# A change to a kernel

A Trainium2 kernel in raw Bass. Each change is traced through the code before it is run; then its result is given, and at the end why.

## The inputs

From the reference program:

~~~python
kernel_name = 'mk_xattn_ffn_d2_seqx_r8_992da3'
~~~

The reference program's inputs, by name, type and shape:

~~~text
x: float32 [128, 64, 128]
ctx_1024: float32 [128, 64, 128]
itok_BxS2_0_2047: int32 [128, 64]
mask_SxS2_bk1: bool [64, 64]
mask_BxS2_bf0: bool [128, 64]
L0_xattn_Wq: float32 [128, 128]
L0_xattn_bq: float32 [128]
L0_xattn_Wk: float32 [128, 128]
L0_xattn_bk: float32 [128]
L0_xattn_Wv: float32 [128, 128]
L0_xattn_bv: float32 [128]
L0_xattn_Wo: float32 [128, 128]
L0_xattn_bo: float32 [128]
L0_ffn_Wg: float32 [128, 8]
L0_ffn_W1: float32 [8, 128, 512]
L0_ffn_W2: float32 [8, 512, 128]
L1_xattn_Wq: float32 [128, 128]
L1_xattn_bq: float32 [128]
L1_xattn_Wk: float32 [128, 128]
L1_xattn_bk: float32 [128]
L1_xattn_Wv: float32 [128, 128]
L1_xattn_bv: float32 [128]
L1_xattn_Wo: float32 [128, 128]
L1_xattn_bo: float32 [128]
L1_ffn_W_fc: float32 [512, 128]
L1_ffn_W_proj: float32 [128, 512]
~~~

## The kernel

This version passes the check below. Parts that the changes do not touch are left out, as marked.

~~~python
from contextlib import ExitStack
import concourse.bass as bass
from concourse import mybir
ALU = mybir.AluOpType
ACT = mybir.ActivationFunctionType
AX = mybir.AxisListType
F32 = mybir.dt.float32
BF16 = mybir.dt.bfloat16
U8 = mybir.dt.uint8
U32 = mybir.dt.uint32
P = 128
BATCH, SEQ, DIM = 128, 64, 128
HEADS, HEAD = 16, 8
TOKENS = BATCH * SEQ
TILES = 4
CHUNK = TILES * P
CHUNKS = TOKENS // CHUNK
HALVES = 2 * TILES
HH = HEADS // 2
PAIRS = HEADS // 2
VW = 2 * (HEAD + 1)
EXPERTS, FF = 8, 512
FC = FF // P
SCALE = HEAD ** -0.5
EPS = 1e-5
MASKED = -3.0e38
TOP = 2
ROWS = 256
HALF_ROWS = ROWS // P
BLOCKS = (TOP * TOKENS + EXPERTS * (ROWS - 1)) // ROWS
REGION = TOKENS + ROWS
SPARE = EXPERTS * REGION
# ... lines 33 to 38 stand in the diff
    with ctx:
        def sb(name, shape, dt=F32):
            return ctx.enter_context(nc.sbuf_tensor(name, shape, dt))
        def sem(name):
            return ctx.enter_context(nc.semaphore(name))
        bank = [ctx.enter_context(nc.psum_tensor(f"bank{i}", [P, 512], F32)) for i in range(8)]
        x = sb("x", [P, CHUNKS * TILES, DIM])
        ident = sb("ident", [P, P])
        identb = sb("identb", [P, P], BF16)
        head_mask = sb("head_mask", [P, HH])
        lower = sb("lower", [P, EXPERTS, EXPERTS])
        before = sb("before", [P, P])
        beforeb = sb("beforeb", [P, P], BF16)
        onesb = sb("onesb", [P, P], BF16)
        region = sb("region", [P, EXPERTS])
        starts = sb("starts", [P, REGION // ROWS])
        block_no = sb("block_no", [P, 1])
        expert_no = sb("expert_no", [P, EXPERTS])
# ... lines 57 to 91 left out
        rows_room = sb("rows_room", [P, RING * TILES, DIM])
        routed = [rows_room[:, i * TILES:(i + 1) * TILES, :] for i in range(RING)]
        y_in = [rows_room[:, i * TOP * TILES:(i + 1) * TOP * TILES, :] for i in range(2)]
        routedT = sb("routedT", [P, CHUNK])
        logits = sb("logits", [P, TILES, EXPERTS])
        above = sb("above", [P, TILES, EXPERTS, EXPERTS])
        equal = sb("equal", [P, TILES, EXPERTS, EXPERTS])
        rank = sb("rank", [P, TILES, EXPERTS])
        chosen = sb("chosen", [P, TOP, TILES, EXPERTS])
        selected = sb("selected", [P, TILES, EXPERTS], BF16)
        seen = sb("seen", [P, EXPERTS], BF16)
        tile_sum = sb("tile_sum", [P, EXPERTS])
        place = sb("place", [P, TILES, EXPERTS])
        picked = sb("picked", [P, TOP, TILES, EXPERTS])
        picked_exp = sb("picked_exp", [P, TOP, TILES, EXPERTS])
        top = sb("top", [P, TILES])
        gsum = sb("gsum", [P, TILES])
        ssum = sb("ssum", [P, TILES])
        gexp = sb("gexp", [P, TILES, EXPERTS])
        top_exp = sb("top_exp", [P, TOP, TILES])
        row = sb("row", [P, TOP, TILES])
        to_row = sb("to_row", [P, TOP, TILES], U32)
        rows_to = sb("rows_to", [P, TOP, TILES], U32)
        row_of = sb("row_of", [P, CHUNKS, TOP * TILES])
        result_row = sb("result_row", [P, CHUNKS, TOP * TILES], U32)
        moved = sb("moved", [P, EXPERTS])
        moved_by = sb("moved_by", [P, CHUNKS, TOP * TILES])
        weight_of = sb("weight_of", [P, CHUNKS, TOP * TILES])
# ... lines 120 to 139 left out
        rows_now = [sb(f"rows_now{i}", [P, TOP * TILES], U32) for i in range(2)]
# ... lines 141 to 150 left out
        s_first = sem("s_first")
        s_const = sem("s_const")
# ... lines 153 to 161 left out
            for name in ("ctx_in0", "ctx_in1", "ctx_turned", "x_turned", "k_made", "q_made", "v_made", "scores",
                         "turned", "pv", "o_turned", "wo", "ctx_evac", "x_evac", "k_evac", "k_ready", "q_ready",
                         "exp", "o_evac", "stats", "rstd", "xhat", "x_bias", "sub", "o_norm", "v_ready", "residual", "bias"):
                A[l][name] = sem(f"s{l}_{name}")
        R = {n: sem(f"sr_{n}") for n in ("stats", "rstd", "xhat", "x_turned", "x_evac", "gate", "dist", "gexp",
                                         "logits", "selected", "place", "placed", "rows", "rows_taken", "scattered", "seen", "counts",
                                         "tails", "zeroed", "spare", "info", "turned_info", "table", "result_rows")}
        E = {n: sem(f"se_{n}") for n in ("in0", "in1", "turned", "evac", "w1", "w2", "hidden", "relu", "y", "out",
                                         "stored0", "stored1", "gathered0", "gathered1", "added")}
        F = {n: sem(f"sf_{n}") for n in ("stats", "rstd", "xhat", "spikes", "count",  "x_turned", "x_evac", "hidden", "relu", "square", "y", "y_evac",
                                         "out")}
        block = ctx.enter_context(nc.Block())
        def tiles_of(t, c):
            return [t[:, bass.ds(c * TILES + j, 1), :].rearrange("p a d -> p (a d)") for j in range(TILES)]
        def chunk_of(t, c):
            return t[:, bass.ds(c * TILES, TILES), :]
        N_FIRST = 16 * (2 + 4 + 4 + 1 + 1)
        N_CONST = 16 * (4 + 4 + 1 + 1 + 4 + 11)
# ... lines 180 to 194 stand in the diff
                for i, n in enumerate(("bq", "bk")):
                    for b in range(2):
                        const(b_qk[l][64 * b:64 * b + 64, i, :], d[f"{n}{l}"].rearrange("(g p) -> p g", g=2),
                              allow_slow_non_contiguous=True)
                const(b_v[l][:, :], d[f"bv{l}"].rearrange("(p a) -> p a", a=1))
                const(b_o[l][:, :], d[f"bo{l}"].rearrange("(a d) -> a d", a=1).broadcast_to([P, DIM]))
            sp.dma_start(ctx_in[1][:, :, :], ctx_d[:, TILES:2 * TILES, :]).then_inc(A[0]["ctx_in1"], 16)
            for b in range(2):
                const(attn_words[64 * b:64 * b + 64, :], d["attn_mask"])
                m = d["pad_mask"].rearrange("(a n b) k -> a b n k", a=1, b=2)[:, b, :, :]
                const(pad_words[64 * b:64 * b + 64, :, :], m.broadcast_to([64, CHUNKS * TILES, SEQ // 4]))
            const(lower[:, :, :], d["lower"])
            const(before[:, :], d["before"])
            const(region[:, :], d["region"])
            const(starts[:, :], d["starts"])
            const(block_no[:, :], d["block_no"])
            const(expert_no[:, :], d["expert_no"])
            const(w_gate[:, :], d["Wg"])
# ... lines 213 to 217 left out
            with sp.Fori(0, CHUNKS // 2 - 1) as i:
                for p in range(2):
                    c = 2 * i + p
                    sp.wait_ge(s_x[p], 16 * (i + 1))
                    sp.dma_start(chunk_of(x, c + 2), chunk_of(x_d, c + 2)).then_inc(s_x[p], 16)
                    sp.wait_ge(A[0]["ctx_turned"], c + 1)
                    sp.dma_start(ctx_in[p][:, :, :], chunk_of(ctx_d, c + 2)).then_inc(A[0][f"ctx_in{p}"], 16)
            sp.wait_ge(s_setup, 1)
            no_tokens = zeros[:, :].rearrange("p (a d) -> p a d", a=1).broadcast_to([P, HALF_ROWS, DIM])
            sp.dma_start(by_expert[SPARE:SPARE + ROWS, :].rearrange("(n p) d -> p n d", p=P), no_tokens)\
              .then_inc(R["spare"], 16)
            free = [sp.alloc_register(f"free{e}") for e in range(EXPERTS)]
            sp.wait_ge(R["tails"], 1)
            sp.load(free, first_free[0:1, 0:EXPERTS])
            for e in range(EXPERTS):
                at = sp.snap(free[e], min_val=e * REGION, max_val=e * REGION + TOKENS)
                sp.dma_start(by_expert[bass.ds(at, ROWS), :].rearrange("(n p) d -> p n d", p=P), no_tokens)\
                  .then_inc(R["zeroed"], 16)
            sp.wait_ge(R["scattered"], 16 * TOP * TILES * CHUNKS)
            sp.wait_ge(R["zeroed"], 16 * EXPERTS)
            sp.wait_ge(R["spare"], 16)
            sp.wait_ge(R["table"], 1)
            rows = [sp.alloc_register(f"load_row{i}") for i in range(2)]
            def load_block(p, r, turned):
                if turned is not None:
                    sp.wait_ge(E["turned"], turned)
                at = sp.snap(r, min_val=0, max_val=SPARE)
                sp.dma_start(x_in[p][:, :, :], by_expert[bass.ds(at, ROWS), :].rearrange("(n p) d -> p n d", p=P))\
                  .then_inc(E[f"in{p}"], 16)
            sp.load(rows, block_row[0:1, 0:2])
            for p in range(2):
                load_block(p, rows[p], None)
            with sp.Fori(0, BLOCKS // 2 - 1) as i:
                sp.load(rows, block_row[0:1, bass.ds(2 * i + 2, 2)])
                for p in range(2):
                    load_block(p, rows[p], 2 * i + p + 1)
            sp.load(rows, block_row[0:1, BLOCKS - 1:BLOCKS + 1])
            load_block(0, rows[0], BLOCKS - 2)
            sp.wait_ge(A[0]["ctx_turned"], CHUNKS)
            for p in range(2):
                sp.dma_start(ctx_in[p][:, :, :], chunk_of(ctx_d, p)).then_inc(A[1][f"ctx_in{p}"], 16)
            with sp.Fori(0, CHUNKS // 2 - 1) as i:
                for p in range(2):
                    sp.wait_ge(A[1]["ctx_turned"], 2 * i + p + 1)
                    sp.dma_start(ctx_in[p][:, :, :], chunk_of(ctx_d, 2 * i + p + 2)).then_inc(A[1][f"ctx_in{p}"], 16)
            with sp.Fori(0, CHUNKS // 2) as i:
                for p in range(2):
                    sp.wait_ge(F["out"], 2 * i + p + 1)
                    sp.dma_start(chunk_of(out_d, 2 * i + p), result[p][:, :, :]).then_inc(s_out[p], 16)
            for p in range(2):
                sp.wait_ge(s_out[p], 16 * (CHUNKS // 2))
        @block.vector
        def _(dve):
# ... lines 271 to 275 left out
            dve.memset(seen[:, :], 0.0).then_inc(R["seen"], 1)
# ... lines 277 to 280 left out
            dve.wait_ge(s_first, N_FIRST)
            dve.tensor_copy(identb[:, :], ident[:, :]).then_inc(s_setup, 1)
            def make_masks():
                dve.wait_ge(s_const, N_CONST)
                am = attn_words[:, :].bitcast(U8).rearrange("p (a k) -> p a k", a=1)
                for c in range(0, CHUNKS * TILES, CHUNKS):
                    part = slice(c, c + CHUNKS)
                    dve.tensor_tensor(mask_add[:, part, :], pad_words[:, part, :].bitcast(U8),
                                      am.broadcast_to([P, CHUNKS, SEQ]), ALU.max)
                dve.drain()
                dve.tensor_scalar(mask_add[:, :, :], mask_add[:, :, :], MASKED, None, ALU.mult)\
                   .then_inc(s_setup, 1)
            def add_expert(c, slot, p, i):
                if slot == 0:
                    dve.wait_ge(E[f"gathered{p}"], 16 * TOP * TILES * (i + 1))
                for j, t in enumerate(tiles_of(x, c)):
                    k = slot * TILES + j
                    w = weight_of[:, bass.ds(c, 1), k:k + 1].rearrange("p a b -> p (a b)")
                    last = dve.scalar_tensor_tensor(out=t, in0=y_in[p][:, k, :], scalar=w, in1=t,
                                                    op0=ALU.mult, op1=ALU.add)
                if slot == TOP - 1:
                    last.then_inc(E["added"], 1)
            def take_stats(c, n=0):
                for j, t in enumerate(tiles_of(x, c)):
                    dve.bn_stats(stats[n][:, j, :], t)
            def mean_var(done, n=0):
                for j in range(TILES):
                    last = dve.bn_aggr(meanvar[n][:, j, :], stats[n][:, j, :])
                last.then_inc(done, 1)
            full = [P, TILES, EXPERTS, EXPERTS]
# ... lines 311 to 370 stand in the diff
                    dve.wait_ge(s["scores"], HALVES * c + u + 1)
                    dve.tensor_reduce(row_max[u % 2][:, :], bank[u % 2][:, :].rearrange("p (h k) -> p h k", h=HH),
                                      AX.X, ALU.max)
                def mask_top(u):
                    if l == 1:
                        dve.tensor_scalar(row_max[u % 2][:, :], row_max[u % 2][:, :], 4.0, 0.25, ALU.mult, ALU.mult)
                        dve.drain()
                def shift(u):
                    m = row_max[u % 2][:, :].rearrange("p (h a) -> p h a", a=1).broadcast_to([P, HH, SEQ])
                    dve.tensor_tensor(shifted[u % 2][:, :, :], bank[u % 2][:, :].rearrange("p (h k) -> p h k", h=HH),
                                      m, ALU.subtract).then_inc(s["sub"], 1)
                def mask_k(c, p, heads):
                    dve.wait_ge(s["k_evac"], c + 1)
                    for h in heads:
                        last = dve.tensor_scalar(k_masked[p][:, :, h, :], kT[:, :, :], head_mask[:, h:h + 1], None,
                                                 ALU.mult)
                    if heads[-1] == HH - 1:
                        last.then_inc(s["k_ready"], 1)
                outputs = bank[4][:, 0:PAIRS * 2 * VW].rearrange("p (h b r d) -> p h b r d", h=PAIRS, b=2, r=2)
                r = rsum[:, :].rearrange("p (h r) -> p h r", r=2)
                def invert_sums(c, j):
                    dve.wait_ge(s["pv"], TILES * c + j + 1)
                    dve.reciprocal(r, outputs[:, :, 0, :, HEAD])
                def normalise():
                    for b in range(2):
                        q = slice(64 * b, 64 * b + 64)
                        last = dve.tensor_tensor(
                            o_norm[q, :].rearrange("p (h r d) -> p h r d", h=PAIRS, r=2),
                            outputs[q, :, b, :, 0:HEAD],
                            r[q, :, :].rearrange("p h (r a) -> p h r a", a=1).broadcast_to([64, PAIRS, 2, HEAD]),
                            ALU.mult)
                    last.then_inc(s["o_norm"], 1)
                def residual(c, p):
                    dve.wait_ge(s["wo"], c + 1)
                    dve.wait_ge(s["x_bias"], c + 1)
                    dve.tensor_tensor(chunk_of(x, c), bank[7][:, :].rearrange("p (j d) -> p j d", j=TILES),
# ... lines 407 to 416 stand in the diff
                            invert_sums(c - 1, 3)
                        if u == 4:
                            invert_sums(c, 0)
                        if u == 6:
                            invert_sums(c, 1)
                        dve.drain()
                        mask_top(u)
                        shift(u)
                        if before is not None:
                            normalise()
                        if u == 2 and not first:
                            residual(c - 1, 1 - p)
                        if u == 0 and not last:
                            if l == 0:
                                dve.wait_ge(s_x[1 - p], 16 * i)
                            take_stats(c + 1)
# ... lines 433 to 441 stand in the diff
                            mean_var(R["stats"], 1)
# ... lines 443 to 449 stand in the diff
                            mask_k(c + 1, 1 - p, (range(4, 6), range(6, 7), range(7, 8))[u - 3])
                    invert_sums(c, 2)
# ... lines 452 to 460 stand in the diff
                    dve.wait_ge(s_x[0], 16)
                for c in range(2):
                    if l == 1:
                        add_expert(c, 0, c, 0)
                        dve.drain()
                        add_expert(c, 1, c, 0)
                        dve.drain()
                    if c == 0:
                        take_stats(0)
                        dve.drain()
                        mean_var(s["stats"])
                mask_k(0, 0, range(HH // 2, HH))
                if l == 0:
                    for c in range(3):
                        if c == 2:
                            dve.wait_ge(s_const, N_CONST)
                            dve.tensor_copy(beforeb[:, :], before[:, :]).then_inc(s_setup, 1)
                        chunk(c, (c + 1) // 2 + 1, c % 2, c == 0, False, None, c)
                    with dve.Fori(0, LOOPS) as i:
                        for q in range(RING):
                            chunk(RING * i + 3 + q, 2 * i + 3 + q // 2, (3 + q) % 2, False, False, None, 3)
                    chunk(CHUNKS - 1, 0, 1, False, True, None, 3)
                else:
                    chunk(0, 1, 0, True, False, 1, 0)
                    with dve.Fori(0, CHUNKS // 2 - 2) as i:
                        for p in range(2):
                            chunk(2 * i + 1 + p, i + 2, 1 - p, False, False, i + 1 + p, 0)
                    chunk(CHUNKS - 3, CHUNKS // 2, 1, False, False, CHUNKS // 2 - 1, 0)
                    chunk(CHUNKS - 2, CHUNKS // 2, 0, False, False, None, 0)
                    chunk(CHUNKS - 1, 0, 1, False, True, None, 0)
                invert_sums(CHUNKS - 1, 3)
                dve.drain()
                normalise()
                residual(CHUNKS - 1, 1)
                dve.drain()
            attention(0)
            dve.drain()
            take_stats(CHUNKS - 1, 1)
# ... lines 499 to 509 stand in the diff
            dve.tensor_copy(counts[:, :], bank[5][:, 0:EXPERTS])
            dve.drain()
            n = REGION // ROWS
            dve.tensor_tensor(started[:, :, :], starts[:, :].rearrange("p (a n) -> p a n", a=1)
                              .broadcast_to([P, EXPERTS, n]), each(counts, n), ALU.is_lt)
            dve.tensor_tensor(first_free[:, :], counts[0:1, :], region[0:1, :], ALU.add).then_inc(R["tails"], 1)
            dve.drain()
            dve.tensor_reduce(nblocks[:, :], started[:, :, :], AX.X, ALU.add)
            dve.drain()
            n_others = nblocks[:, :].rearrange("p (a e) -> p a e", a=1).broadcast_to([P, EXPERTS, EXPERTS])
            dve.tensor_tensor(earlier[:, :, :], lower[:, :, :], n_others, ALU.mult)
            dve.drain()
            dve.tensor_reduce(first_block[:, :], earlier[:, :, :], AX.X, ALU.add)
            dve.drain()
            dve.tensor_scalar(within[:, :], first_block[:, :], -1.0, block_no[:, 0:1], ALU.mult, ALU.add)
            dve.drain()
            dve.tensor_tensor(active_in[:, :], within[:, :], nblocks[:, :], ALU.is_lt)
            dve.scalar_tensor_tensor(out=candidate[:, :], in0=within[:, :], scalar=float(ROWS), in1=region[:, :],
                                     op0=ALU.mult, op1=ALU.add)
            dve.drain()
            dve.scalar_tensor_tensor(out=active[:, :], in0=within[:, :], scalar=0.0, in1=active_in[:, :],
                                     op0=ALU.is_ge, op1=ALU.mult)
            dve.drain()
            dve.tensor_tensor(candidate[:, :], candidate[:, :], active[:, :], ALU.mult)
            dve.tensor_tensor(active_in[:, :], expert_no[:, :], active[:, :], ALU.mult)
            dve.tensor_reduce(block_info[:, 2:3], active[:, :], AX.X, ALU.add)
            dve.drain()
            dve.tensor_reduce(block_info[:, 0:1], candidate[:, :], AX.X, ALU.add)
            dve.tensor_reduce(block_info[:, 1:2], active_in[:, :], AX.X, ALU.add)
            dve.drain()
            dve.tensor_scalar(block_info[:, 2:3], block_info[:, 2:3], 0.5, float(SPARE), ALU.is_lt, ALU.mult)
            dve.drain()
            dve.tensor_tensor(block_info[:, 0:1], block_info[:, 0:1], block_info[:, 2:3], ALU.add)\
# ... lines 543 to 547 left out
            dve.tensor_scalar(moved[:, :], nblocks[:, :], -float(ROWS), float(REGION), ALU.mult, ALU.add)
            dve.drain()
            for e in reversed(range(1, EXPERTS)):
                dve.tensor_scalar(moved_by[:, :, :], row_of[:, :, :], float(e * REGION), moved[:, e - 1:e],
                                  ALU.is_ge, ALU.mult)
                dve.drain()
                dve.tensor_tensor(row_of[:, :, :], row_of[:, :, :], moved_by[:, :, :], ALU.subtract)
                dve.drain()
            dve.tensor_copy(result_row[:, :, :], row_of[:, :, :]).then_inc(R["result_rows"], 1)
            make_masks()
            experts_now = [dve.alloc_register(f"expert{i}") for i in range(3)]
            def lay_weights(b, p, r, k, free):
# ... lines 560 to 562 left out
                dve.tensor_copy(w_now[p][:, k, :], w12[:, k:k + 1, bass.ds(e, 1), :].rearrange("p k a f -> p (k a f)"))\
# ... lines 564 to 575 left out
            with dve.Fori(1, BLOCKS // 2) as i:
                dve.load(experts_now, block_expert[0:1, bass.ds(2 * i, 3)])
# ... lines 578 to 586 left out
            def spiking(c, p, last):
                dve.wait_ge(F["y_evac"], c + 1)
                for t in range(STEPS - 1):
                    dve.scalar_tensor_tensor(out=mem[:, :], in0=neg[t][:, :], scalar=-BETA, in1=y_sb[p][:, :],
                                             op0=ALU.mult, op1=ALU.add)
# ... lines 592 to 594 left out
                    dve.scalar_tensor_tensor(out=neg[t + 1][:, :], in0=neg[t][:, :], scalar=-THRESHOLD,
                                             in1=mem[:, :], op0=ALU.is_lt, op1=ALU.subtract)
                    if t == STEPS - 2 and not last:
                        dve.wait_ge(F["xhat"], c + 4)
                    dve.tensor_scalar(spikes[p][:, t, :], neg[t][:, :], -THRESHOLD, None, ALU.is_lt)
# ... lines 600 to 604 left out
                dve.tensor_scalar(spikes[p][:, STEPS - 1, :], neg[STEPS - 1][:, :], -THRESHOLD, None, ALU.is_lt)\
                   .then_inc(F["spikes"], 1)
            def finish(c, p, stored):
# ... lines 608 to 610 left out
                dve.scalar_tensor_tensor(out=result[p][:, :, :],
                                         in0=bank[5][:, :].rearrange("p (j d) -> p j d", j=TILES),
                                         scalar=1.0 / STEPS, in1=chunk_of(x, c), op0=ALU.mult, op1=ALU.add)\
# ... lines 614 to 640 left out
        def _(pool):
            pool.memset(power[:, :], -0.5)
            pool.memset(eps[:, :], EPS).then_inc(R["rows_taken"], 1)
            pool.drain()
            def layer_norm(c, s, n=0):
                pool.wait_ge(s["stats"], c + 1)
                pool.tensor_tensor(var[:, :], meanvar[n][:, :, 1], eps[:, :], ALU.add)
                pool.drain()
                pool.tensor_tensor(rstd[n][:, :], var[:, :], power[:, :], ALU.pow)
                pool.drain()
                pool.tensor_tensor(square[:, :], rstd[n][:, :], rstd[n][:, :], ALU.mult)
                pool.drain()
                pool.tensor_tensor(square[:, :], square[:, :], var[:, :], ALU.mult)
                pool.drain()
                pool.tensor_scalar(square[:, :], square[:, :], -0.5, 1.5, ALU.mult, ALU.add)
                pool.drain()
                pool.tensor_tensor(rstd[n][:, :], rstd[n][:, :], square[:, :], ALU.mult)
                pool.drain()
# ... lines 659 to 665 stand in the diff
                    .then_inc(R["rows_taken"], 1)
                pool.drain()
                for k in range(TOP):
# ... lines 669 to 675 stand in the diff
                    layer_norm(c, s)
                    if not first:
                        pool.wait_ge(s["residual"], c - 1)
                    bo = b_o[l][:, :].rearrange("p (a d) -> p a d", a=1).broadcast_to([P, TILES, DIM])
                    pool.tensor_tensor(x_bias[p][:, :, :], chunk_of(x, c), bo, ALU.add).then_inc(s["x_bias"], 1)
                    if l == 0 and q is None and c >= 2 or q is not None:
                        if q is not None or c > 2:
                            pool.wait_ge(R["xhat"], c - 2)
                        layer_norm(c - 2, R, 1)
                    if q is not None:
                        scatter(c - RING, q)
                    if l == 1 and ahead:
                        gather(c + 2, p, False)
                if l == 1:
                    gather(0, 0, True)
                pool.wait_ge(s["bias"], 2)
                chunk(0, 0, True, False)
                if l == 1:
                    gather(1, 1, True)
                    gather(2, 0, False)
                chunk(1, 1, True, True)
                if l == 0:
                    for c in range(2, RING):
                        chunk(c, c % 2, False, False)
                    with pool.Fori(1, CHUNKS // RING) as i:
                        for q in range(RING):
                            chunk(RING * i + q, q % 2, False, False, q)
                    return
                with pool.Fori(1, CHUNKS // 2 - 1) as i:
                    for p in range(2):
                        chunk(2 * i + p, p, False, True)
                for p in range(2):
                    chunk(CHUNKS - 2 + p, p, False, False)
            attention(0)
            pool.wait_ge(R["xhat"], CHUNKS - 2)
            layer_norm(CHUNKS - 2, R, 1)
            scatter(CHUNKS - 4, (CHUNKS - 4) % RING)
# ... lines 713 to 719 stand in the diff
                rows = result_row[:, bass.ds(c, 1), :].rearrange("p a k -> p (a k)")
                pool.tensor_tensor(rows_now[p][:, :], rows, zeros[:, 0:TOP * TILES].bitcast(U32), ALU.add)
                pool.drain()
                for k in range(TOP * TILES):
                    pool.indirect_dma_start(y_in[p][:, k, :], None, results[:, :], bass.IndirectOffsetOnAxis(
                        ap=rows_now[p][:, k:k + 1], axis=0)).then_inc(E[f"gathered{p}"], 16)
            pool.wait_ge(R["result_rows"], 1)
            pool.wait_ge(E["stored0"], 16 * (BLOCKS // 2 + 1))
            pool.wait_ge(E["stored1"], 16 * (BLOCKS // 2))
            attention(1)
            with pool.Fori(0, CHUNKS) as c:
                layer_norm(c, F)
        @block.scalar
        def _(act):
            def copy(dst, src):
                return act.activation(dst, src, ACT.Copy)
            def norm(c, s, n=0, dst=None, tiles=range(TILES)):
                if tiles[0] == 0:
                    act.wait_ge(s_first, N_FIRST)
                    act.wait_ge(s["rstd"], c + 1)
                t = tiles_of(x, c)
                for j in tiles:
                    last = act.activation((xhat if dst is None else dst)[:, j, :], t[j], ACT.Identity,
# ... lines 743 to 748 left out
            def gate_exp(c):
                act.wait_ge(R["dist"], c + 1)
                act.activation(gexp[:, :, :], gexp[:, :, :], ACT.Exp).then_inc(R["gexp"], 1)
            act.wait_ge(s_first, N_FIRST)
            act.wait_ge(s_setup, 1)
            def attention(l):
# ... lines 755 to 801 left out
                def chunk(c, p, first, last, back=0, q=None):
                    exponent(c, 0)
                    if back >= 2:
                        norm(c - 2, R, 1, routed[(q - 2) % RING], range(2, TILES))
# ... lines 806 to 810 left out
                    if back >= 2:
# ... lines 812 to 834 left out
                    if back >= 2:
                        gate_exp(c - 2)
                    if back >= 1:
                        norm(c - 1, R, 1, routed[(q - 1) % RING], range(0, 2))
# ... lines 839 to 845 left out
                if l == 0:
                    for c in range(3):
                        chunk(c, c % 2, c == 0, False, c, c % RING)
                    with act.Fori(0, LOOPS) as i:
                        for q in range(RING):
                            chunk(RING * i + 3 + q, (3 + q) % 2, False, False, 3, (3 + q) % RING)
                    chunk(CHUNKS - 1, 1, False, True, 3, (CHUNKS - 1) % RING)
# ... lines 853 to 863 left out
            def relu(dst, n, s, slot):
                act.wait_ge(s["hidden"], n + 1)
                act.activation(dst, bank[slot][:, :], ACT.Relu).then_inc(s["relu"], 1)
            norm(CHUNKS - 2, R, 1, routed[(CHUNKS - 2) % RING], range(2, TILES))
            take_routed(CHUNKS - 2)
            norm(CHUNKS - 1, R, 1, routed[(CHUNKS - 1) % RING])
# ... lines 870 to 886 left out
            def store_result(b, p):
                act.wait_ge(E["out"], b + 1)
                act.dma_start(results[bass.ds(b * ROWS, ROWS), :].rearrange("(n p) d -> p n d", p=P), y_out[p][:, :, :])\
# ... lines 890 to 935 left out
        def _(pe):
            pe.wait_ge(s_first, N_FIRST)
            pe.wait_ge(s_setup, 1)
            def turn(dst, src, done):
                for j in range(TILES):
                    last = pe.transpose(dst[:, j * P:(j + 1) * P], src[:, j, :], ident[:, :])
# ... lines 942 to 946 left out
            def gate(c, chunks):
# ... lines 948 to 952 left out
                last.then_inc(R["gate"], 1)
            def count_before(c):
                pe.wait_ge(R["seen"], c + 1)
                pe.wait_ge(R["selected"], c + 1)
                out = bank[5][:, 0:TILES * EXPERTS].rearrange("p (j e) -> p j e", j=TILES)
                pe.matmul(out, beforeb[:, :], selected[:, :, :], start=True, stop=False)
                for j in range(TILES - 1):
                    pe.matmul(out[:, j + 1:TILES, :], onesb[:, :],
                              selected[:, j:j + 1, :].broadcast_to([P, TILES - 1 - j, EXPERTS]), start=False, stop=False)
                pe.matmul(out, onesb[:, :], seen[:, :].rearrange("p (a e) -> p a e", a=1)
                          .broadcast_to([P, TILES, EXPERTS]), start=False, stop=True).then_inc(R["place"], 1)
            def attention(l):
# ... lines 965 to 969 left out
                def project(dst, w, src, done):
                    v = src[:, :].rearrange("c (j b t) -> c j b t", j=TILES, b=2)
                    for g in range(2):
                        for b in range(2):
                            last = pe.matmul(dst[64 * b:64 * b + 64, g * 256:(g + 1) * 256]
# ... lines 975 to 995 left out
                def scores(c, p, u):
# ... lines 997 to 1000 left out
                    if l == 1:
                        m = mask_add[:, bass.ds(c * TILES + j, 1), :].broadcast_to([P, HH, SEQ])
# ... lines 1003 to 1037 left out
                def chunk(c, i, p, first, last, back=0, q=None):
                    if back >= 3:
                        pe.wait_ge(s["q_ready"], c + 1)
                        count_before(c - 3)
                    for u in range(HALVES):
# ... lines 1043 to 1045 left out
                        if u == 1:
# ... lines 1047 to 1050 left out
                            if back >= 3:
                                pe.wait_ge(R["placed"], c - 2)
# ... lines 1053 to 1056 left out
                            if back >= 2:
                                turn_routed(c - 2, (q - 2) % RING, c)
                        if u == 2:
                            if back >= 2:
# ... lines 1061 to 1064 left out
                        if u == 3 and back >= 2:
                            gate(c - 2, c)
                        if u == 4:
                            turn_o(c, 0, 5)
                            weigh(c, p, 2)
                            if back >= 2:
                                pe.wait_ge(R["logits"], c - 1)
# ... lines 1072 to 1095 left out
                pe.matmul(bank[7][:, 0:DIM], b_v[l][:, :].broadcast_to([P, P]), wo, start=True, stop=True)\
# ... lines 1097 to 1104 left out
                if l == 0:
                    for c in range(3):
                        if c == 2:
                            pe.wait_ge(s_const, N_CONST)
                            pe.wait_ge(s_setup, 2)
                        chunk(c, (c + 1) // 2, c % 2, c == 0, False, c, c % RING)
                    with pe.Fori(0, LOOPS) as i:
                        for q in range(RING):
                            chunk(RING * i + 3 + q, 2 * i + 2 + q // 2, (3 + q) % 2, False, False, 3, (3 + q) % RING)
                    chunk(CHUNKS - 1, 0, 1, False, True, 3, (CHUNKS - 1) % RING)
# ... lines 1115 to 1124 left out
            for c in range(CHUNKS - 2, CHUNKS):
                turn_routed(c, c % RING, CHUNKS)
                gate(c, CHUNKS)
                count_before(c)
            pe.wait_ge(R["seen"], CHUNKS + 1)
            pe.wait_ge(R["placed"], CHUNKS)
            pe.matmul(bank[5][:, 0:EXPERTS], onesb[:, :], seen[:, :], start=True, stop=True).then_inc(R["counts"], 1)
# ... lines 1132 to 1242 left out
def kernel(x, ctx_1024, itok_BxS2_0_2047, mask_SxS2_bk1, mask_BxS2_bf0,
# ... lines 1244 to 1252 left out
    arrays = {
# ... lines 1254 to 1265 left out
        "region": np.tile(np.arange(EXPERTS, dtype=np.float32) * REGION, (P, 1)),
# ... lines 1267 to 1269 left out
        "lower": np.broadcast_to(np.tril(np.ones((EXPERTS, EXPERTS), np.float32), -1), (P, EXPERTS, EXPERTS)).copy(),
# ... lines 1271 to 1278 left out
~~~

## The check

Each version is built for the chip and then run in the instruction-level simulator with its race detector on. The run must end, and the outputs must be finite and agree with the reference within bounds. A version can fail by a data race, a semaphore race, a deadlock, NaN or inf, wrong values, a read of memory that it has not written, or a refusal by the build. The simulator fills memory that was never written with NaN and refuses most reads of bytes that still belong to an earlier tile.

## Change 1, to the kernel above

~~~diff
--- before.py
+++ after.py
@@ -33,6 +33,7 @@
 SCRATCH = SPARE + ROWS
 RING = 4
 LOOPS = (CHUNKS - 4) // RING
+STEPS_OF_ROUTING = 6
 STEPS, BETA, THRESHOLD = 5, 0.9, 1.0
 def program(nc, d):
     ctx = ExitStack()
@@ -180,15 +181,15 @@
         @block.sync
         def _(sp):
             def const(dst, src, **how):
-                sp.dma_start(dst, src, **how).then_inc(landed[0], 16)
-            landed = [s_first]
+                sp.dma_start(dst, src, **how).then_inc(landed, 16)
+            landed = s_first
             const(ident[:, :], d["ident"])
             const(head_mask[:, :], d["head_mask"])
             sp.dma_start(ctx_in[0][:, :, :], ctx_d[:, 0:TILES, :]).then_inc(A[0]["ctx_in0"], 16)
             sp.dma_start(x[:, 0:TILES, :], x_d[:, 0:TILES, :]).then_inc(s_x[0], 16)
             for l in range(2):
                 if l == 1:
-                    landed[0] = s_const
+                    landed = s_const
                     sp.dma_start(chunk_of(x, 1), chunk_of(x_d, 1)).then_inc(s_x[1], 16)
                 for i, n in enumerate(("Wq", "Wk", "Wv", "Wo")):
                     const(w_attn[l][:, i, :], d[f"{n}{l}"])
@@ -311,60 +312,60 @@
             top_full = [P, TOP, TILES, EXPERTS]
             def split(t):
                 return t.rearrange("p (a j) e -> p a j e", a=1).broadcast_to(top_full)
-            def choose(c):
-                dve.wait_ge(R["gate"], c + 1)
-                dve.tensor_copy(logits[:, :, :], bank[7][:, 0:TILES * EXPERTS].rearrange("p (j e) -> p j e", j=TILES))\
-                   .then_inc(R["logits"], 1)
-                yield
-                dve.tensor_reduce(top[:, :], logits[:, :, :], AX.X, ALU.max)
-                other = logits[:, :, :].rearrange("p j (a e) -> p j a e", a=1).broadcast_to(full)
-                own = logits[:, :, :].rearrange("p j (e a) -> p j e a", a=1).broadcast_to(full)
-                low = lower[:, :, :].rearrange("p (a e) f -> p a e f", a=1).broadcast_to(full)
-                dve.tensor_tensor(above[:, :, :, :], other, own, ALU.is_gt)
-                dve.tensor_tensor(equal[:, :, :, :], other, own, ALU.is_equal)
-                yield
-                t = top[:, :].rearrange("p (j a) -> p j a", a=1).broadcast_to([P, TILES, EXPERTS])
-                dve.tensor_tensor(gexp[:, :, :], logits[:, :, :], t, ALU.subtract).then_inc(R["dist"], 1)
-                dve.tensor_tensor(equal[:, :, :, :], equal[:, :, :, :], low, ALU.mult)
-                yield
-                dve.tensor_tensor(above[:, :, :, :], above[:, :, :, :], equal[:, :, :, :], ALU.add)
-                yield
-                dve.tensor_reduce(rank[:, :, :], above[:, :, :, :], AX.X, ALU.add)
-                yield
-                dve.tensor_scalar(selected[:, :, :], rank[:, :, :], TOP - 0.5, None, ALU.is_lt)\
-                   .then_inc(R["selected"], 1)
-                for k in range(TOP):
-                    dve.tensor_scalar(chosen[:, k, :, :], rank[:, :, :], float(k), None, ALU.is_equal)
-                yield
-            def find_rows(c):
-                first_row = region[:, :].rearrange("p (a e) -> p a e", a=1).broadcast_to([P, TILES, EXPERTS])
-                dve.wait_ge(R["place"], c + 1)
-                dve.tensor_tensor(place[:, :, :], bank[5][:, 0:TILES * EXPERTS].rearrange("p (j e) -> p j e", j=TILES),
-                                  first_row, ALU.add).then_inc(R["placed"], 1)
-                dve.tensor_reduce(tile_sum[:, :], selected[:, :, :].rearrange("p j e -> p e j"), AX.X, ALU.add)
-                dve.wait_ge(R["gexp"], c + 1)
-                dve.tensor_reduce(gsum[:, :], gexp[:, :, :], AX.X, ALU.add)
-                dve.tensor_tensor(picked_exp[:, :, :, :], chosen[:, :, :, :], split(gexp[:, :, :]), ALU.mult)
-                yield
-                dve.tensor_tensor(seen[:, :], seen[:, :], tile_sum[:, :], ALU.add).then_inc(R["seen"], 1)
-                dve.tensor_tensor(picked[:, :, :, :], chosen[:, :, :, :], split(place[:, :, :]), ALU.mult)
-                dve.tensor_reduce(top_exp[:, :, :], picked_exp[:, :, :, :], AX.X, ALU.add)
-                yield
-                dve.tensor_reduce(row[:, :, :], picked[:, :, :, :], AX.X, ALU.add)
-                dve.scalar_tensor_tensor(out=ssum[:, :], in0=gsum[:, :], scalar=1e-9, in1=top_exp[:, 0, :],
-                                         op0=ALU.mult, op1=ALU.add)
-                yield
-                dve.wait_ge(R["rows_taken"], c + 1)
-                dve.tensor_copy(to_row[:, :, :], row[:, :, :]).then_inc(R["rows"], 1)
-                dve.tensor_copy(row_of[:, bass.ds(c, 1), :], row[:, :, :].rearrange("p (a k) j -> p a (k j)", a=1))
-                dve.tensor_tensor(ssum[:, :], ssum[:, :], top_exp[:, 1, :], ALU.add)
-                yield
-                dve.reciprocal(ssum[:, :], ssum[:, :])
-                yield
-                r = ssum[:, :].rearrange("p (a j) -> p a j", a=1).broadcast_to([P, TOP, TILES])
-                w = weight_of[:, bass.ds(c, 1), :].rearrange("p a (k j) -> p (a k) j", k=TOP)
-                dve.tensor_tensor(w, top_exp[:, :, :], r, ALU.mult)
-                yield
+            def choose(c, step):
+                if step == 0:
+                    dve.wait_ge(R["gate"], c + 1)
+                    dve.tensor_copy(logits[:, :, :], bank[7][:, 0:TILES * EXPERTS].rearrange("p (j e) -> p j e", j=TILES))\
+                       .then_inc(R["logits"], 1)
+                if step == 1:
+                    dve.tensor_reduce(top[:, :], logits[:, :, :], AX.X, ALU.max)
+                    other = logits[:, :, :].rearrange("p j (a e) -> p j a e", a=1).broadcast_to(full)
+                    own = logits[:, :, :].rearrange("p j (e a) -> p j e a", a=1).broadcast_to(full)
+                    dve.tensor_tensor(above[:, :, :, :], other, own, ALU.is_gt)
+                    dve.tensor_tensor(equal[:, :, :, :], other, own, ALU.is_equal)
+                if step == 2:
+                    low = lower[:, :, :].rearrange("p (a e) f -> p a e f", a=1).broadcast_to(full)
+                    t = top[:, :].rearrange("p (j a) -> p j a", a=1).broadcast_to([P, TILES, EXPERTS])
+                    dve.tensor_tensor(gexp[:, :, :], logits[:, :, :], t, ALU.subtract).then_inc(R["dist"], 1)
+                    dve.tensor_tensor(equal[:, :, :, :], equal[:, :, :, :], low, ALU.mult)
+                if step == 3:
+                    dve.tensor_tensor(above[:, :, :, :], above[:, :, :, :], equal[:, :, :, :], ALU.add)
+                if step == 4:
+                    dve.tensor_reduce(rank[:, :, :], above[:, :, :, :], AX.X, ALU.add)
+                if step == 5:
+                    dve.tensor_scalar(selected[:, :, :], rank[:, :, :], TOP - 0.5, None, ALU.is_lt)\
+                       .then_inc(R["selected"], 1)
+                    for k in range(TOP):
+                        dve.tensor_scalar(chosen[:, k, :, :], rank[:, :, :], float(k), None, ALU.is_equal)
+            def find_rows(c, step):
+                if step == 0:
+                    first_row = region[:, :].rearrange("p (a e) -> p a e", a=1).broadcast_to([P, TILES, EXPERTS])
+                    dve.wait_ge(R["place"], c + 1)
+                    dve.tensor_tensor(place[:, :, :], bank[5][:, 0:TILES * EXPERTS].rearrange("p (j e) -> p j e", j=TILES),
+                                      first_row, ALU.add).then_inc(R["placed"], 1)
+                    dve.tensor_reduce(tile_sum[:, :], selected[:, :, :].rearrange("p j e -> p e j"), AX.X, ALU.add)
+                    dve.wait_ge(R["gexp"], c + 1)
+                    dve.tensor_reduce(gsum[:, :], gexp[:, :, :], AX.X, ALU.add)
+                    dve.tensor_tensor(picked_exp[:, :, :, :], chosen[:, :, :, :], split(gexp[:, :, :]), ALU.mult)
+                if step == 1:
+                    dve.tensor_tensor(seen[:, :], seen[:, :], tile_sum[:, :], ALU.add).then_inc(R["seen"], 1)
+                    dve.tensor_tensor(picked[:, :, :, :], chosen[:, :, :, :], split(place[:, :, :]), ALU.mult)
+                    dve.tensor_reduce(top_exp[:, :, :], picked_exp[:, :, :, :], AX.X, ALU.add)
+                if step == 2:
+                    dve.tensor_reduce(row[:, :, :], picked[:, :, :, :], AX.X, ALU.add)
+                    dve.scalar_tensor_tensor(out=ssum[:, :], in0=gsum[:, :], scalar=1e-9, in1=top_exp[:, 0, :],
+                                             op0=ALU.mult, op1=ALU.add)
+                if step == 3:
+                    dve.wait_ge(R["rows_taken"], c + 1)
+                    dve.tensor_copy(to_row[:, :, :], row[:, :, :]).then_inc(R["rows"], 1)
+                    dve.tensor_copy(row_of[:, bass.ds(c, 1), :], row[:, :, :].rearrange("p (a k) j -> p a (k j)", a=1))
+                    dve.tensor_tensor(ssum[:, :], ssum[:, :], top_exp[:, 1, :], ALU.add)
+                if step == 4:
+                    dve.reciprocal(ssum[:, :], ssum[:, :])
+                if step == 5:
+                    r = ssum[:, :].rearrange("p (a j) -> p a j", a=1).broadcast_to([P, TOP, TILES])
+                    w = weight_of[:, bass.ds(c, 1), :].rearrange("p a (k j) -> p (a k) j", k=TOP)
+                    dve.tensor_tensor(w, top_exp[:, :, :], r, ALU.mult)
             def attention(l):
                 s = A[l]
                 def top_score(c, u):
@@ -407,10 +408,6 @@
                                       x_bias[p][:, :, :], ALU.add).then_inc(s["residual"], 1)
                 def chunk(c, i, p, first, last, ahead, back):
                     top_score(c, 0)
-                    if l == 0 and back >= 3:
-                        finding = find_rows(c - 3)
-                    if l == 0 and back >= 2:
-                        choosing = choose(c - 2)
                     for u in range(HALVES):
                         before = (u - 4) // 2 if u in (4, 6) else 3 if u == 1 and not first else None
                         if u == 1 and not first:
@@ -433,9 +430,9 @@
                         if u == 1 and not last:
                             mean_var(s["stats"])
                         if l == 0 and back >= 2 and u == 4:
-                            next(choosing)
-                        if l == 0 and back >= 3 and 1 <= u < 7:
-                            next(finding)
+                            choose(c - 2, 0)
+                        if l == 0 and back >= 3 and 1 <= u <= STEPS_OF_ROUTING:
+                            find_rows(c - 3, u - 1)
                         if l == 0 and back >= 1 and u == 3:
                             take_stats(c - 1, 1)
                         if l == 0 and back >= 1 and u == 4:
@@ -443,7 +440,7 @@
                         if u + 1 < HALVES:
                             top_score(c, u + 1)
                         if l == 0 and back >= 2 and u > 4:
-                            next(choosing)
+                            choose(c - 2, u - 4)
                         if l == 1 and u in (5, 6) and ahead is not None:
                             add_expert(c + 2, u - 5, p, ahead)
                         if u in (3, 4, 5) and not last:
@@ -452,9 +449,9 @@
                     dve.drain()
                     normalise()
                     if l == 0 and back >= 2:
-                        next(choosing)
+                        choose(c - 2, 4)
                         dve.drain()
-                        next(choosing)
+                        choose(c - 2, 5)
                 dve.wait_ge(s["bias"], 1)
                 dve.tensor_tensor(b_o[l][:, :], b_o[l][:, :], bank[7][:, 0:DIM], ALU.add).then_inc(s["bias"], 1)
                 if l == 0:
@@ -499,11 +496,12 @@
             dve.drain()
             mean_var(R["stats"], 1)
             for c in range(CHUNKS - 3, CHUNKS):
-                for step in find_rows(c):
+                for step in range(STEPS_OF_ROUTING):
+                    find_rows(c, step)
                     dve.drain()
-                if c < CHUNKS - 1:
-                    for step in choose(c + 1):
-                        dve.drain()
+                for step in range(STEPS_OF_ROUTING if c < CHUNKS - 1 else 0):
+                    choose(c + 1, step)
+                    dve.drain()
             def each(t, n):
                 return t[:, :].rearrange("p (e a) -> p e a", a=1).broadcast_to([P, EXPERTS, n])
             dve.wait_ge(R["counts"], 1)
@@ -659,7 +657,7 @@
                 pool.tensor_tensor(square[:, :], meanvar[n][:, :, 0], rstd[n][:, :], ALU.mult)
                 pool.drain()
                 pool.tensor_scalar(shift[n][:, :], square[:, :], -1.0, None, ALU.mult).then_inc(s["rstd"], 1)
-            def scatter(c, q):
+            def scatter(c, q, reused=True):
                 pool.wait_ge(R["rows"], c + 1)
                 pool.tensor_tensor(rows_to[:, :, :], to_row[:, :, :],
                                    zeros[:, 0:TOP * TILES].bitcast(U32).rearrange("p (k j) -> p k j", k=TOP), ALU.add)\
@@ -669,7 +667,8 @@
                     for j in range(TILES):
                         pool.indirect_dma_start(by_expert[:, :], bass.IndirectOffsetOnAxis(
                             ap=rows_to[:, k, j:j + 1], axis=0), routed[q][:, j, :], None).then_inc(R["scattered"], 16)
-                pool.wait_ge(R["scattered"], 16 * TOP * TILES * (c + 1))
+                if reused:
+                    pool.wait_ge(R["scattered"], 16 * TOP * TILES * (c + 1))
             def attention(l):
                 s = A[l]
                 def chunk(c, p, first, ahead, q=None):
@@ -713,7 +712,7 @@
             pool.wait_ge(R["xhat"], CHUNKS - 1)
             layer_norm(CHUNKS - 1, R, 1)
             for c in range(CHUNKS - 3, CHUNKS):
-                scatter(c, c % RING)
+                scatter(c, c % RING, False)
             def gather(c, p, first):
                 if not first:
                     pool.wait_ge(E["added"], c - 1)
~~~

### Trace

1. The hunks in order.
 - Constant `STEPS_OF_ROUTING = 6` is added at module level.
 - `sp`: `landed` changes from a one-element list to a plain name (`s_first`, then `s_const`).
 - `dve`: `choose` and `find_rows` change from generators to functions taking a step. They touch `logits`, `above`, `equal`, `gexp`, `rank`, `selected`, `chosen`, `place`, `picked`, `row`, `to_row`, `seen`, `weight_of`, banks 7 and 5, and the R semaphores.
 - `chunk` in `dve`: the generator creation is removed, and `next(...)` becomes calls with step numbers.
 - Tail in `dve`: loops over steps.
 - `pool`: `scatter` gains `reused=True`, which guards its closing wait on `R["scattered"]`.
 - Tail in `pool`: the last three scatters pass `False`. Buffers are `to_row`, `rows_to`, `routed[q]` and `by_expert`.

2. Numbers: TOKENS = 8192, CHUNK = 512, CHUNKS = 16, TOP * TILES = 8, RING = 4, LOOPS = 3. One scatter adds 16 * 8 = 128 to `R["scattered"]`.

3. Does `const` see the second value of `landed`? `const` and both assignments sit in the same body `_`, so `landed` is a local of `_` and a closure cell of `const`. The cell is read at each call. Before the loop and for l = 0 it is `s_first`; from l = 1 on it is `s_const`. It is assigned before the first call `const(ident...)`. The increments go where they went, and `N_FIRST` and `N_CONST` still count the same transfers.

4. Do the steps of `choose` match the former yields? The old segments were: copy of logits; top/above/equal; gexp and equal * low; above + equal; rank; selected and chosen. New steps 0 to 5 hold the same instructions. `other` and `own` are built and used in step 1. `low` moves to step 2, which is its only user. `full` comes from outside. No local crosses a step, so no name is undefined.

5. Schedule of `choose` in `chunk` with c = 5, back = 3. Old: one `next` at u = 4, one each at u = 5, 6, 7, then two after the loop. New: step 0 at u = 4, u - 4 = 1, 2, 3 at u = 5, 6, 7, then 4, `dve.drain()`, 5. These are the same positions in program order. For c = 2 (back = 2) the call is `choose(0, ...)`, as before; for c = 15, `choose(13, ...)`. The drains between steps 0 to 3 are those each trip places before `shift(u)`, unchanged in place.

6. Schedule of `find_rows`: old condition `1 <= u < 7`, new `1 <= u <= 6`, with step u - 1 = 0..5. Its steps are: place, tile_sum, gsum, picked_exp; seen, picked, top_exp; row and ssum; to_row, row_of, ssum; reciprocal; weight_of. The order is identical. `first_row` is used only in step 0, `r` and `w` only in step 5. For c = 3 the first call is `find_rows(0, 0)`, for c = 15 `find_rows(12, 0)`. At u = 4, `choose(c - 2, 0)` still precedes `find_rows(c - 3, 3)`.

7. Tail in `dve`, c = 13: find_rows(13) steps 0..5, each followed by a drain, then choose(14) steps 0..5 with drains. c = 14: find_rows(14), choose(15). c = 15: find_rows(15), and `range(0)` gives no choose. The generators also ended in a `yield`, so each had six drains. Same stream; no wait or increment is lost.

8. `scatter`, middle trip: in `Fori(1, 4)` at i = 2, q = 1, `scatter(5, 1)` keeps the default, so Pool waits for `scattered` >= 128 * 6 = 768 before anything later. The tail `scatter(12, 0)` waits for 1664. Thus the write of `rows_to` in scatter 13 comes after all earlier transfers.

9. Tail scatters 13, 14 and 15 have no closing wait. Is the total still met? SP waits for `16 * TOP * TILES * CHUNKS` = 2048, which only all 256 transfers together can reach. No intermediate value is named by a `wait_ge` in the printed lines after 1664, so two scatters sharing the semaphore do not make the count of such a wait ambiguous.

10. Are `routed[1]`, `routed[2]`, `routed[3]` rewritten too early? Chunks 13, 14, 15 are their last users in this phase. Their next writer by alias is `y_in` in `gather`, which comes after Pool waits on `E["stored0"]` and `E["stored1"]`. Those results need blocks loaded by SP after its 2048 wait. The flag's name fits this room, and the reuse is closed.

11. What else did the wait guard? `rows_to` is one tensor, `sb("rows_to", [P, TOP, TILES], U32)`, with no second copy. In scatter 13, eight `indirect_dma_start` take `ap=rows_to[:, k, j:j + 1]` as offsets. Scatter 14 then does `pool.wait_ge(R["rows"], 15)` and `pool.tensor_tensor(rows_to[:, :, :], to_row[:, :, :], ...)`. Does any line put the end of the eight offset reads before this write?

12. `R["rows"]` reaches 15 by DVE in find_rows(14) step 3. DVE there waits on `R["rows_taken"]` >= 15. The initial memset gives 1 and scatters 0..13 give 14 more, each from the `tensor_tensor` that precedes the transfers, so the chain covers the copy of scatter 13 and nothing of its transfers. `R["place"]` and `R["gexp"]` in find_rows(14) come from the tensor and scalar engines and name no scatter completion. Pool's `drain()` stands after the new `tensor_tensor`, not before it.

13. Might Pool's own queue order close it? The Trainium skill's DMA page says the Pool queue's descriptors are built by a pair of Q7 cores and that the guarantee is the completion semaphore. Its GPSIMD page warns that consecutive Pool instructions are not a barrier between Q7 cores: core 5 may overwrite its `rows_to` partitions 80..95 for scatter 14 while another core still reads offsets for scatter 13. Issue order alone therefore does not order the read against the write.

14. Comparison with `gather`: `rows_now` has two copies, and the third gather first waits `E["added"]` >= c - 1, which implies the transfers using that copy ended. For `rows_to` only the removed wait had that role. The same pair recurs between scatters 14 and 15.

15. `by_expert` writes from scatters 13, 14 and 15 have no closing wait between them. The `seen` prefix gives each token its own row, and eight unordered transfers per scatter already share the tensor, so this adds no collision.

16. Weighing: the step rewrite and `landed` are neutral, and the total count still ends at 2048, so no hang is expected. The one open place is the rewrite of `rows_to` against the offset reads of the scatter before it (scatter 14 against 13, and scatter 15 against 14), ordered by nothing. The race detector should meet it before any value is compared. The remaining doubt is whether offsets count as read at issue, in which case the version would pass. The forecast is a data race on `rows_to`.

Verdict before the run: it fails with a data race (chance of passing: 24 in 100).

### Result

The version failed with a data race.

~~~text
RaceCondition: Single-core race (core 0)
WRITE(rows_to) without proper synchronization with prior op READ(rows_to) that updates sr_scattered to 1680, but this WRITE only waited on sr_scattered >= 1664.
Prior Instruction I-3560 :  PL DMACopy out=[dt.float32@by_expert_set:[[128, 67840], [1, 128]]] in=[dt.float32@rows_room_set+512:[[2048, 128], [1, 128]], dt.uint32@rows_to_set:[[8, 128], [1, 1]], R[Pool_last_index_3558]] queue=qPoolDynamic mode=Copy oob_is_err=True cce_op=AluOpType.bypass single_packet=False ant_dge_precooked=False  update:S[sr_scattered]+=16
Current Instruction I-3583 :  PL TensorTensor wait:S[sr_rows]>=15 out=[dt.uint32@rows_to_set:[[8, 128], [1, 8]]] in=[dt.uint32@to_row_set:[[8, 128], [1, 8]], dt.uint32@zeros_set:[[128, 128], [1, 8]]] op=AluOpType.add  update:S[sr_rows_taken]++1
~~~

## Trying a fix

Steps 11 to 14 found this fault. The offset read that updates `sr_scattered` to 1680 is the first transfer of scatter 13; 1664 is the closing wait of scatter 12. The write waiting on `sr_rows` >= 15 is scatter 14's, and the `False` in the tail call exposes it.

~~~diff
--- before.py
+++ after.py
@@ -713,5 +713,5 @@
             layer_norm(CHUNKS - 1, R, 1)
             for c in range(CHUNKS - 3, CHUNKS):
-                scatter(c, c % RING, False)
+                scatter(c, c % RING, c < CHUNKS - 1)
             def gather(c, p, first):
                 if not first:
~~~

Pool now waits for 1792 after scatter 13 and 1920 after scatter 14, so each rewrite of `rows_to` follows all earlier offset reads. Scatter 15 has no successor and keeps the dropped wait. SP still needs 2048 before loading blocks, and `gather` waits on their stored results before reusing `rows_room`. The remaining risk is an omitted link in that chain, or another Pool use of those buffers. That risk is small. Chance of passing: 90 in 100.

The patched version passed the check.

The run confirms that waits for 1792 and 1920 before the two later rewrites of `rows_to` satisfy the check, and that scatter 15 can drop its own; the patched version was not run on a chip. The patch cures the fault. Of the three waits the change removed, only that of scatter 15 stays removed. A separate copy of `rows_to` for each of the last three scatters would be another place to mend (not run).

## Why change 1 failed

The deciding rule is that a write must be ordered after the earlier read of the same bytes. The message names the update of `sr_scattered` to 1680 that ends this read, and no wait before the write covers it. Before the change, the unconditional closing wait of each `scatter` supplied it.

A chip is at risk too (not run): the Trainium skill's DMA and GPSIMD pages say that a pair of Q7 cores generates the descriptors, and that another core may start the next Pool instruction early. Core 5 could overwrite its partitions 80 to 95 while the pair still needs the old offsets. The `pool.drain()` stands after the rewrite and does not protect it. Wrong offsets would put token rows in wrong places.

The trace in hindsight. The forecast of a data race was right. Steps 11 and 12 decided it: one `rows_to`, and a `rows_taken` chain that ends before the transfers. Step 9 is false in "only all 256 transfers together can reach": it is 8 * 16 = 128 transfers, each adding 16, giving 2048. The first result settles step 16's doubt: the checker ties the offset read to the transfer's completion, not its issue. Steps 3 to 7, on `landed` and the step functions, are supported by the patched version, which leaves those lines alone and passes. The recurrence between scatters 14 and 15 that step 14 names is not shown by the message; the patched version closes it with the wait after scatter 14. Its pass also agrees with step 10: the last scatter needs no closing wait for the sake of `routed[3]`.

To carry over. When a DMA's completion wait is removed because its data buffer is not reused, check the offset tensor of the indirect DMA as well: a single copy rewritten by the next call needs that wait, or another order that puts the rewrite after the transfers that read the offsets.
